# A change to a kernel

A Trainium2 kernel in Tile for eight cores. Each change is traced through the code before it is run; then its result is given, and at the end why.

## The inputs

From the reference program:

~~~python
kernel_name = 'mk_macaron_d2_jaxref_r8_dedac5'
~~~

The reference program's inputs, by name, type and shape, before any split over the cores:

~~~text
L0_attn_x: bfloat16 [16, 512, 128]
L0_attn_Wq: bfloat16 [128, 128]
L0_attn_Wk: bfloat16 [128, 32]
L0_attn_Wv: bfloat16 [128, 32]
L0_attn_Wo: bfloat16 [128, 128]
L0_ffn_Win: bfloat16 [128, 64]
L0_ffn_bin_: bfloat16 [64]
L0_ffn_W1: bfloat16 [64, 16]
L0_ffn_b1: bfloat16 [64, 16]
L0_ffn_W2: bfloat16 [64, 16]
L0_ffn_b2: bfloat16 [64]
L0_ffn_Wout: bfloat16 [64, 128]
L0_ffn_bout: bfloat16 [128]
L1_attn_W_toP: bfloat16 [128, 64]
L1_attn_W_U: bfloat16 [128, 64, 4]
L1_attn_W_F: bfloat16 [128, 64]
L1_attn_W_V: bfloat16 [64, 4]
L1_attn_W_lam: bfloat16 [64, 64]
L1_attn_B_mat: bfloat16 [64, 64]
L1_attn_C_mat: bfloat16 [64, 64]
L1_attn_W_fromP: bfloat16 [64, 128]
L1_ffn_gate_w: bfloat16 [8, 128]
L1_ffn_w1: bfloat16 [8, 128, 512]
L1_ffn_w2: bfloat16 [8, 512, 128]
~~~

## The kernel

This version passes the check below. Parts that the changes do not touch are left out, as marked.

~~~python
import numpy as np
import concourse.bass as bass
from concourse import mybir
from concourse.kernels.custom_comms.mesh import tile_mesh_allgather_device
F32 = mybir.dt.float32
F16 = mybir.dt.float16
BF = mybir.dt.bfloat16
AF = mybir.ActivationFunctionType
OP = mybir.AluOpType
AX = mybir.AxisListType
P = 128
NB = 2
NIT = 5
def input_shard_spec():
    return {"L0_attn_x": (("core_a", "core_b", "hbm"), None, None)}
def _consts():
    p = np.arange(P)
    t = np.arange(512, dtype=np.float32)
    inv = 1.0 / 10000.0 ** (np.arange(4, dtype=np.float32) / 4.0)
    fr = t[None, :] * inv[(p % 8) % 4][:, None]
    ident = np.eye(P)
    upper = (p[:, None] < p[None, :]).astype(np.float32)
    ones = np.ones((P, P))
    iota1 = np.tile(np.repeat(np.arange(1, P + 1), 2)[None, :], (P, 1))
# ... lines 25 to 30 left out
    hm = ((p[:, None] % 32) // 8 == np.arange(4)[None, :]).astype(np.float32)
    gm = (p[:, None] // 32 == np.arange(4)[None, :]).astype(np.float32)
    grid = (p[:, None] // 8) * 16.0 ** (-np.arange(1, NIT + 1))[None, :]
    f = np.concatenate([hm, np.full((P, 4), -0.5), gm, grid], axis=1).astype(np.float32)
    return h, f
def kernel(tc, ins, outs):
    nc = tc.nc
# ... lines 38 to 40 left out
    cf_d = nc.inline_tensor(cf, name="constf")
    with (
        nc.allow_low_precision("fp16 operands"),
        tc.sbuf_pool(name="w", bufs=1) as wp,
        tc.sbuf_pool(name="wk0", bufs=1) as wk0,
        tc.sbuf_pool(name="wk1", bufs=1) as wk1,
        tc.psum_pool(name="sc", bufs=2) as psc,
        tc.psum_pool(name="acc0", bufs=2) as pacc0,
        tc.psum_pool(name="acc1", bufs=2) as pacc1,
    ):
        wks = [wk0, wk1]
        paccs = [pacc0, pacc1]
        pacc = pacc0
        X = [wp.tile([P, 4, P], F32, name=f"X{n}") for n in range(NB)]
        xin = [wp.tile([P, 4, P], BF, name=f"xin{n}") for n in range(NB)]
        CH = wp.tile([P, 1664], F16, name="CH")
        REP = wp.tile([64, 1024], F16, name="REP")
        CF = wp.tile([P, cf.shape[1]], F32, name="CF")
        def xload(n, eng):
            eng.dma_start(out=xin[n][:], in_=ins["L0_attn_x"][n].rearrange("(p b) d -> p b d", b=4))
# ... lines 61 to 65 left out
        ones = CH[:, 256:384]
        iota2 = CH[:, 384:640]
        cosT = CH[:, 640:1152]
        sinT = CH[:, 1152:1664]
# ... lines 70 to 73 left out
        BK = wp.tile([P, 136], F16, name="BK")
        def load(name, shape, src, eng=None):
            t = wp.tile(shape, BF, name=name)
            (eng or nc.sync).dma_start(out=t[:], in_=src)
            return t
        I = ins
# ... lines 80 to 97 left out
        WU = load("WU", [P, 64, 4], I["L1_attn_W_U"][:, :, :])
        WVb = load("WVb", [P, 64, 4], I["L1_attn_W_V"][:, :].flatten().partition_broadcast(P).rearrange("p (a b) -> p a b", b=4))
        Wlam = wp.tile([P, 64], BF, name="Wlam")
# ... lines 101 to 104 left out
        w1 = wp.tile([P, 8, 512], BF, name="w1")
        w2 = wp.tile([P, 32, P], BF, name="w2")
        nc.sync.dma_start(out=BK[:], in_=ch_d[:, 2688:2824])
        WF = load("WF", [P, 64], I["L1_attn_W_F"][:, :])
        for g in range(4):
            nc.sync.dma_start(out=w1[:, 2 * g:2 * g + 2, :], in_=I["L1_ffn_w1"][2 * g:2 * g + 2].rearrange("e d f -> d e f"))
        for g in range(4):
            nc.sync.dma_start(out=w2[:, 8 * g:8 * g + 8, :], in_=I["L1_ffn_w2"][2 * g:2 * g + 2].rearrange("e (t p) d -> p (e t) d", p=P))
        tok = {}
        free = {}
        def vc(n, mode=1, ptr=0):
            return (64 + n / mode + 59 * ptr) / 960
        def ac(n, ps=1, ptr=0):
            return ((61 if ps else 112) + n + 112 * ptr) / 1200
        def gc(n):
            return 0.13 + n / 1000
        def mm(n, k=1):
            return k * max(0.03, n / 1950)
        class Ring:
            def __init__(self, name, pool, n):
                self.name, self.pool, self.n, self.i = name, pool, n, 0
            def get(self, shape, dt, name):
                k = (self.name, self.i % self.n)
                self.i += 1
                return self.pool.tile(shape, dt, name=name, tag=self.name), k
        class Strm:
            def __init__(self, sid, gen, prio):
                self.sid, self.gen, self.prio = sid, gen, prio
                self.op = next(gen)
        def key(sid, d):
            return d if isinstance(d, tuple) else (sid, d)
        def prio(s):
            return s.prio + (1.5 if s.sid == 0 and ("g", "exp0") in tok else 0.0)
        def merge(streams):
            streams = list(streams)
            while streams:
                best = None
                for s in streams:
                    engs, cost, deps, outs_ = s.op
                    if not isinstance(cost, tuple):
                        cost = (cost,) * len(engs)
                    rdy = 0.0
                    ok = True
                    for d in deps:
                        k = key(s.sid, d)
                        if k not in tok:
                            if len(k) == 2 and isinstance(k[0], str) and k[0] != "g":
                                continue
                            ok = False
                            break
                        rdy = max(rdy, tok[k])
                    if not ok:
                        continue
                    for e, c in zip(engs, cost):
                        st = max(rdy, free.get(e, 0.0))
                        sc = st + prio(s) + (c if len(engs) > 1 else 0) * 0.5
                        if best is None or sc < best[0]:
                            best = (sc, s, e, st, c, outs_)
                assert best is not None, [(s.sid, s.op) for s in streams]
                _, s, e, st, c, outs_ = best
                free[e] = st + c
                for o in outs_:
                    tok[key(s.sid, o)] = st + c + (0.2 if e != "G" else 0.15)
                try:
                    s.op = s.gen.send(e)
                except StopIteration:
                    streams.remove(s)
        ENG = {"V": nc.vector, "A": nc.scalar, "G": nc.gpsimd}
        rsc = Ring("sc", psc, 2)
        racc = [Ring("acc", paccs[0], 2), Ring("acc", paccs[1], 2)]
        racc[0].name, racc[1].name = "acc0", "acc1"
        def copy(e, out, in_):
            if e == "A":
                nc.scalar.copy(out=out, in_=in_)
            else:
                ENG[e].tensor_copy(out=out, in_=in_)
        W = {}
        def g(name):
            return ("g", name)
        def prepF():
            A = W["A"] = wp.tile([P, 64, 16], F16, name="A")
            yield "V", 1.1, [g("W1b")], [g("A")]
            nc.vector.tensor_tensor(out=A[:], in0=Win[:].unsqueeze(2).broadcast_to([P, 64, 16]),
                                    in1=W1b[:].rearrange("p (m h) -> p m h", h=16), op=OP.mult)
            bias8 = wp.tile([8, 2, P], F32, name="bias8")
            yield "G", 0.4, [g("small")], ["b0"]
            nc.gpsimd.tensor_tensor(out=bias8[:, 0, :].rearrange("p (m h) -> p m h", h=16),
                                    in0=bin8[:].unsqueeze(2).broadcast_to([8, 8, 16]),
                                    in1=W18[:].rearrange("p (m h) -> p m h", h=16), op=OP.mult)
            yield "G", 0.4, ["b0"], ["b1"]
            nc.gpsimd.tensor_tensor(out=bias8[:, 0, :], in0=bias8[:, 0, :], in1=b18[:], op=OP.add)
            yield "G", 0.2, [g("small")], ["b2"]
            nc.gpsimd.tensor_scalar(out=bias8[:, 1, :], in0=W28[:], scalar1=0.5, scalar2=None, op0=OP.mult)
            i32f = wp.tile([8, 8], F32, name="i32f")
            yield "G", 0.1, [g("CH")], ["i32"]
            nc.gpsimd.tensor_copy(out=i32f[:], in_=ident[0:8, 0:8])
            pb, kb = racc[0].get([P, 16], F32, "pb")
            yield "P", 0.3, ["b1", "b2", "i32", kb], ["pb"]
            nc.tensor.transpose(pb[:, 0:8], bias8[:, 0, :], i32f[:])
            nc.tensor.transpose(pb[:, 8:16], bias8[:, 1, :], i32f[:])
            fcol = W["fcol"] = wp.tile([P, 16], F32, name="fcol")
            yield "V", vc(16), ["pb"], [g("fcol"), kb]
            nc.vector.tensor_copy(out=fcol[:], in_=pb[:])
            pr, kr = racc[0].get([1, P], F32, "pr")
            yield "P", 0.1, [g("small"), kr], ["pr"]
            nc.tensor.matmul(pr[:], lhsT=b2c[:], rhs=Wout[:], start=True, stop=True)
            brow = W["brow"] = wp.tile([1, 4, P], F16, name="brow")
            brf = wp.tile([1, P], F32, name="brf")
            yield "V", vc(128), ["pr"], ["brf", kr]
            nc.vector.tensor_tensor(out=brf[:], in0=pr[:], in1=bout[:], op=OP.add)
            yield "G", gc(512), ["brf"], [g("brow")]
            nc.gpsimd.tensor_scalar(out=brow[:], in0=brf[:].unsqueeze(1).broadcast_to([1, 4, P]), scalar1=0.5, scalar2=None, op0=OP.mult)
            W2o = W["W2o"] = wp.tile([P, 8, P], F16, name="W2o")
            for hf in range(2):
                pw, kw = racc[0].get([P, 4, P], F32, "pw")
                yield "P", 0.4, [g("REP"), kw], ["pw"]
                for j in range(4):
                    c = 4 * hf + j
                    nc.tensor.matmul(pw[:, j, :], lhsT=REP[:, c * P:(c + 1) * P], rhs=Wout[:], start=True, stop=True, skip_group_check=True)
                yield "V", vc(512), ["pw", g("fcol")], [g("W2o"), kw]
                nc.vector.tensor_tensor(out=W2o[:, 4 * hf:4 * hf + 4, :], in0=pw[:],
                                        in1=fcol[:, 8 + 4 * hf:12 + 4 * hf].unsqueeze(2).broadcast_to([P, 4, P]), op=OP.mult)
        def prepA():
            yield "G", 0.33, [g("Wq")], []
            Wqr = W["Wqr"] = wp.tile([P, 16, 8], BF, name="Wqr")
            nc.gpsimd.tensor_scalar(out=Wqr[:, :, 0:4], in0=Wq[:, :, 4:8], scalar1=-1.0, scalar2=None, op0=OP.mult)
            yield "G", 0.18, [], []
            nc.gpsimd.tensor_copy(out=Wqr[:, :, 4:8], in_=Wq[:, :, 0:4])
            Wkp = W["Wkp"] = wp.tile([P, 4, 4, 8], BF, name="Wkp")
            yield "G", 0.23, [], ["wkp"]
            nc.gpsimd.tensor_copy(out=Wkp[:], in_=Wk[:].unsqueeze(2).broadcast_to([P, 4, 4, 8]))
            Wkr = W["Wkr"] = wp.tile([P, 16, 8], BF, name="Wkr")
            Wkp16 = Wkp[:].rearrange("p a b c -> p (a b) c")
            yield "G", 0.33, ["wkp"], []
            nc.gpsimd.tensor_scalar(out=Wkr[:, :, 0:4], in0=Wkp16[:, :, 4:8], scalar1=-1.0, scalar2=None, op0=OP.mult)
            yield "G", 0.18, ["wkp"], [g("WA")]
            nc.gpsimd.tensor_copy(out=Wkr[:, :, 4:8], in_=Wkp16[:, :, 0:4])
            id32 = W["id32"] = wp.tile([P, P], F32, name="id32")
            yield "G", 0.26, [], [g("id32")]
            nc.gpsimd.tensor_copy(out=id32[:], in_=ident)
            gwh = wp.tile([8, P], F16, name="gwh")
# ... lines 246 to 250 left out
            gT = W["gT"] = wp.tile([P, 8], F16, name="gT")
            yield "V", vc(8), ["pg2"], [g("gT"), k]
            nc.vector.tensor_copy(out=gT[:], in_=pg2[:])
            WtF = W["WtF"] = wp.tile([P, 2, 64], F16, name="WtF")
            tmpU = wp.tile([P, 64, 4], F32, name="tmpU")
            yield "G", 0.63, [g("WU")], ["tmpU"]
            nc.gpsimd.tensor_tensor(out=tmpU[:], in0=WU[:], in1=WVb[:], op=OP.mult)
            sU = wp.tile([P, 64], F32, name="sU")
# ... lines 259 to 267 left out
            lamb = W["lamb"] = wp.tile([P, 1], F32, name="lamb")
            yield "V", vc(1), ["pl"], [g("lamb"), k]
            nc.vector.tensor_scalar(out=lamb[64:128, :], in0=pl[64:128, :], scalar1=0.25, scalar2=None, op0=OP.mult)
            identb = wp.tile([64, 64], BF, name="identb")
# ... lines 272 to 276 left out
            CT = wp.tile([64, 64], BF, name="CT")
# ... lines 278 to 282 left out
            WH = W["WH"] = wp.tile([P, P], F16, name="WH")
# ... lines 284 to 287 left out
        def chain(n):
# ... lines 289 to 291 left out
            VAn = wk.tile([P, 4, 4, 9], F16, name="VA")
            yield "G", 0.1, [], []
            nc.gpsimd.memset(VAn[:, :, :, 8:9], 1.0)
            def lnorm(perm=False):
                st = wk.tile([P, 4, 6], F32, name="st")
                mv = wk.tile([P, 4, 2], F32, name="mv")
                x = src[0]
                for b in range(4):
                    yield "V", 0.2, ["X"], []
                    nc.vector.bn_stats(out=st[:, b, :], in_=x[:, b, :])
                for b in range(4):
                    yield "V", 0.075, [], ["mv"]
                    nc.vector.bn_aggr(out=mv[:, b, :], in_=st[:, b, :])
                ve = wk.tile([P, 4], F32, name="ve")
                rs = wk.tile([P, 4], F32, name="rs")
                yield "V", 0.07, [], ["ve"]
                nc.vector.tensor_scalar(out=ve[:], in0=mv[:, :, 1], scalar1=1e-5, scalar2=None, op0=OP.add)
                yield "G", 1.0, ["ve"], ["rs"]
                nc.gpsimd.tensor_tensor(out=rs[:], in0=ve[:], in1=mhalf, op=OP.pow)
                xn = wk.tile([P, 4, P], F16, name="xn")
                pt, k = ra.get([P, 4, P], F16, "pt")
                for b in range(4):
                    yield "V", 0.256, ["rs", "mv"], ["xn"]
                    nc.vector.tensor_scalar(out=xn[:, b, :], in0=x[:, b, :], scalar1=mv[:, b, 0:1],
                                            scalar2=rs[:, b:b + 1], op0=OP.subtract, op1=OP.mult)
                    yield "P", 0.09, ["xn", k], ["pt"]
                    nc.tensor.transpose(pt[:, b, :], xn[:, b, :], ident)
                xnT = wk.tile([P, 512], F16, name="xnT")
                e = yield "VA", (vc(512, 2), ac(512)), ["pt"], ["xnT", k]
                if perm:
                    copy(e, xnT[:].rearrange("d (p b) -> d p b", b=4), pt[:].rearrange("d b p -> d p b"))
                else:
                    copy(e, xnT[:], pt[:].rearrange("p b d -> p (b d)"))
                return xn, xnT
            def resid(po, k):
                yield "V", vc(512), ["po"], ["X", k]
                nc.vector.tensor_tensor(out=Xn[:], in0=po[:], in1=src[0][:], op=OP.add)
                src[0] = Xn
            def ffn():
                xn, xnT = yield from lnorm()
                A, fcol, W2o, brow = (W.get(q) for q in ("A", "fcol", "W2o", "brow"))
                H = wk.tile([P, 8, 512], F16, name="H", tag="Hh")
                po = None
                def down(c):
                    for b in range(4):
                        nc.tensor.matmul(po[:, b, :], lhsT=H[:, c, b * P:(b + 1) * P], rhs=W["W2o"][:, c, :], start=False,
                                         stop=(c == 7 and b == 3), skip_group_check=True)
                for c in range(8):
                    ph, k = rf.get([P, 512], F32, "ph") if False else rsc.get([P, 512], F32, "ph")
                    yield "P", mm(512), ["xnT", g("A"), k], ["ph%d" % c]
                    nc.tensor.matmul(ph[:], lhsT=W["A"][:].rearrange("p m h -> p (m h)")[:, c * P:(c + 1) * P], rhs=xnT[:], start=True, stop=True)
                    e = yield "VA", (vc(512, 1, 1), ac(512, 1, 1)), ["ph%d" % c, g("fcol")], ["H%d" % c, k]
                    fc = W["fcol"]
                    if e == "V":
                        nc.vector.tensor_scalar(out=H[:, c, :], in0=ph[:], scalar1=fc[:, c:c + 1], scalar2=0.0, op0=OP.add, op1=OP.max)
                    else:
                        nc.scalar.activation(out=H[:, c, :], in_=ph[:], func=AF.Relu, bias=fc[:, c:c + 1])
                    if c == 1:
                        po, kp = ra.get([P, 4, P], F32, "po")
                        yield "P", mm(512), [g("brow"), kp], []
                        nc.tensor.matmul(po[:].rearrange("p b d -> p (b d)"), lhsT=ones[0:1, :], rhs=W["brow"][:].rearrange("p b d -> p (b d)"),
                                         start=True, stop=False, skip_group_check=True)
                    if c >= 2:
                        yield "P", mm(128, 4), ["H%d" % (c - 2), g("W2o")], []
                        down(c - 2)
                yield "P", mm(128, 4), ["H6"], []
                down(6)
                yield "P", mm(128, 4), ["H7"], ["po"]
                down(7)
                yield from resid(po, kp)
            def attn():
                xn, xnT = yield from lnorm(True)
                pv, kv = ra.get([P, 4, 32], F32, "pv")
                yield "P", 0.2, ["xnT", kv], ["pv"]
                for b in range(4):
                    nc.tensor.matmul(pv[:, b, :], lhsT=xnT[:, b * P:(b + 1) * P], rhs=Wv[:], start=True, stop=True, skip_group_check=True)
                QG = wk.tile([P, 4, 512], F16, name="QG")
                KX = wk.tile([P, 4, 512], F16, name="KX")
                for nm in ("k", "q"):
                    p0, k = rsc.get([P, 2, 512], F32, "pq")
                    yield "P", mm(512, 2), ["xnT", g("WA"), k], ["pq" + nm]
                    wa = Wq[:].rearrange("p a b -> p (a b)") if nm == "q" else W["Wkp"][:].rearrange("p a b c -> p (a b c)")
                    wb = W["Wqr" if nm == "q" else "Wkr"]
                    nc.tensor.matmul(p0[:, 0, :], lhsT=wa, rhs=xnT[:], start=True, stop=True, skip_group_check=True)
                    nc.tensor.matmul(p0[:, 1, :], lhsT=wb[:].rearrange("p a b -> p (a b)"), rhs=xnT[:], start=True, stop=True, skip_group_check=True)
                    t1 = wk.tile([P, 512], F16, name="t1" + nm)
                    t2 = wk.tile([P, 512], F16, name="t2" + nm)
                    yield "V", vc(512), ["pq" + nm, g("cos")], []
                    nc.vector.tensor_tensor(out=t1[:], in0=p0[:, 0, :], in1=cosT, op=OP.mult)
                    yield "V", vc(512), [], ["t" + nm, k]
                    nc.vector.tensor_tensor(out=t2[:], in0=p0[:, 1, :], in1=sinT, op=OP.mult)
                    r = wk.tile([P, 512], F16, name="r" + nm)
                    yield "V", vc(512, 2), ["t" + nm], ["r" + nm]
                    nc.vector.tensor_tensor(out=r[:], in0=t1[:], in1=t2[:], op=OP.add)
                    dst, msk = (QG, gmask) if nm == "q" else (KX, hmask)
                    for i in range(4):
                        e = yield "VA", (0.263, ac(512, 0, 1)), ["r" + nm], [nm + str(i)]
                        if e == "V":
                            nc.vector.tensor_scalar(out=dst[:, i, :], in0=r[:], scalar1=msk[:, i:i + 1], scalar2=None, op0=OP.mult)
                        else:
                            nc.scalar.activation(out=dst[:, i, :], in_=r[:], func=AF.Copy, scale=msk[:, i:i + 1])
                yield "V", vc(128), ["pv"], ["VA", kv]
                nc.vector.tensor_copy(out=VAn[:, :, :, 0:8], in_=pv[:].rearrange("p b (c e) -> p b c e", e=8))
                rec = wk.tile([P, 4, 16], F32, name="rec")
                yn = wk.tile([P, 4, 4, 4, 8], F16, name="yn")
                work = []
                for cp in range(2):
                    for i in range(4):
                        for tl in ([(0, 512)], [(1, 384)], [(2, 256), (3, 128)]):
                            work.append((cp, i, tl))
                Ys = {}
                pend = []
                def pv_(item):
                    cp, i, tl, pe, idx = item
                    if cp not in Ys:
                        Ys[cp] = ra.get([P, 4, 2, 4, 9], F32, "Y") + (True,)
                    Y, ky, st = Ys[cp]
                    nmm = sum(2 * (4 - kb) for kb, _ in tl)
                    yield "P", nmm * 0.04, ["pm%d" % (idx % 4), "VA", ky], ["Y%d" % cp, "pe%d" % (idx % 4)]
                    for cc in range(2):
                        c = 2 * cp + cc
                        off = 0
                        for kb, w in tl:
                            for qb in range(kb, 4):
                                nc.tensor.matmul(Y[:, qb, cc, i, :], lhsT=pe[:, cc, off + (qb - kb) * P:off + (qb - kb + 1) * P],
                                                 rhs=VAn[:, kb, c, :], start=st, stop=False, skip_group_check=True)
                                st = False
                            off += w
                    Ys[cp] = (Y, ky, False)
                    if idx in (11, 23):
                        yield "V", vc(32 * 8), ["Y%d" % cp], ["rec"]
                        nc.vector.reciprocal(out=rec[:, :, 8 * cp:8 * cp + 8].rearrange("p b (c i) -> p b c i", i=4), in_=Y[:, :, :, :, 8])
                        for b in range(4):
                            yield "V", vc(64), ["rec"], ["yn", ky]
                            nc.vector.tensor_tensor(out=yn[:, b, 2 * cp:2 * cp + 2], in0=Y[:, b, :, :, 0:8],
                                                    in1=rec[:, b, 8 * cp:8 * cp + 8].rearrange("p (c i) -> p c i", i=4).unsqueeze(3).broadcast_to([P, 2, 4, 8]), op=OP.mult)
                for idx, (cp, i, tl) in enumerate(work):
                    ps, k = rsc.get([P, 2, 512], F32, "ps")
                    tot = sum(w for _, w in tl)
                    d = ["k%d" % i, "q%d" % (2 * cp), "q%d" % (2 * cp + 1), k]
                    if n == 1:
                        d.append(g("exp0"))
                    yield "P", mm(tot, 2), d, ["ps"]
                    for cc in range(2):
                        c = 2 * cp + cc
                        off = 0
                        for kb, w in tl:
                            nc.tensor.matmul(ps[:, cc, off:off + w], lhsT=KX[:, i, kb * P:(kb + 1) * P],
                                             rhs=QG[:, c, kb * P:512], start=True, stop=True, skip_group_check=True)
                            off += w
                    pe = wk.tile([P, 2, 512], BF, name="pe", bufs=4)
                    yield "A", ac(2 * tot), ["ps", "pe%d" % (idx % 4)] if idx >= 4 else ["ps"], ["ex", k] + ([g("exp%d" % n)] if idx == 22 else [])
                    nc.scalar.activation(out=pe[:, :, 0:tot], in_=ps[:, :, 0:tot], func=AF.Exp, scale=8 ** -0.5)
                    nb = len(tl)
                    pv4 = pe[:].rearrange("p c (b q) -> p c b q", q=256)[:, :, 0:nb, 0:P]
                    yield "G", 0.1 + 0.256 * nb, ["ex"], ["pm%d" % (idx % 4)]
# ... lines 448 to 458 left out
                yT = wk.tile([P, P, 4], F16, name="yT")
# ... lines 460 to 463 left out
                for b in range(4):
                    nc.tensor.matmul(po[:, b, :], lhsT=yT[:, :, b], rhs=Wo[:], start=True, stop=True, skip_group_check=True)
                yield from resid(po, k)
            def scan():
                xn, xnT = yield from lnorm(True)
                p0, k0 = ra.get([P, 512], F32, "ptf")
                yield "P", mm(512), ["xnT", g("WtF"), k0], ["p0"]
                nc.tensor.matmul(p0[:], lhsT=W["WtF"][:].rearrange("p a b -> p (a b)"), rhs=xnT[:], start=True, stop=True)
                TS = wk.tile([P, 512], F16, name="TS")
                th = wk.tile([P, 512], F16, name="th")
                yield "A", ac(512), ["p0"], ["th"]
                nc.scalar.activation(out=th[64:128, :], in_=p0[64:128, :], func=AF.Tanh, scale=0.5)
                yield "V", vc(512), ["p0"], ["tt", k0]
                nc.vector.tensor_copy(out=TS[0:64, :], in_=p0[0:64, :])
                pu, k = rsc.get([P, 2, 512], F32, "pu")
                yield "P", mm(512), ["th", k], ["pl"]
                nc.tensor.matmul(pu[64:128, 0, :], lhsT=Wlam[64:128, :], rhs=th[64:128, :], start=True, stop=True, skip_group_check=True)
                yield "P", mm(512), ["tt"], ["pu"]
                nc.tensor.matmul(pu[64:128, 1, :], lhsT=Bm[:], rhs=TS[0:64, :], start=True, stop=True, skip_group_check=True)
                lam = wk.tile([P, 512], F32, name="lam")
                yield "A", ac(512, 1, 1), ["pl", g("lamb")], ["l0"]
                nc.scalar.activation(out=lam[64:128, :], in_=pu[64:128, 0, :], func=AF.Tanh, scale=0.25, bias=W["lamb"][64:128, :])
                yield "V", vc(512, 2), ["l0"], ["lam"]
                nc.vector.tensor_scalar(out=lam[64:128, :], in0=lam[64:128, :], scalar1=0.5, scalar2=0.5, op0=OP.mult, op1=OP.add)
                yield "V", 1.12, ["lam", "pu"], ["s", k]
                nc.vector.tensor_tensor_scan(out=TS[64:128, :], data0=lam[64:128, :], data1=pu[64:128, 1, :], initial=0.0,
                                             op0=OP.mult, op1=OP.add)
                po, k = ra.get([P, 4, P], F32, "po")
                yield "P", mm(128, 4), ["s", g("WH"), g("WH2"), k], ["po"]
                for b in range(4):
                    nc.tensor.matmul(po[:, b, :], lhsT=TS[:].rearrange("r (p b) -> r p b", b=4)[:, :, b], rhs=W["WH"][:], start=True, stop=True, skip_group_check=True)
                yield from resid(po, k)
            def moe():
# ... lines 497 to 501 left out
                mx = wk.tile([P, 4], F32, name="mx")
                yield "V", vc(32), ["pg"], ["mx"]
                nc.vector.tensor_reduce(out=mx[:], in_=pg[:], axis=AX.X, op=OP.max)
                es = wk.tile([P, 4, 8], F32, name="es")
                yield "V", vc(32), ["mx"], ["es", k]
                nc.vector.tensor_tensor(out=es[:], in0=pg[:], in1=mx[:].unsqueeze(2).broadcast_to([P, 4, 8]), op=OP.subtract)
                tz = wk.tile([P, 4, 8], F32, name="tz")
                yield "A", ac(32, 0), ["es"], ["tz"]
                nc.scalar.activation(out=tz[:], in_=es[:], func=AF.Tanh, scale=0.5)
                dz = wk.tile([P, 4, 8], F32, name="dz")
# ... lines 512 to 515 left out
                ez = wk.tile([P, 4, 8], F32, name="ez")
                yield "V", vc(32), ["dz"], ["ez"]
                nc.vector.scalar_tensor_tensor(out=ez[:], in0=tz[:], scalar=1.0, in1=dz[:], op0=OP.add, op1=OP.mult)
                sm = wk.tile([P, 4], F32, name="sm")
# ... lines 520 to 523 left out
                ppr = wk.tile([P, 4, 16, 8], F32, name="ppr")
# ... lines 525 to 529 left out
                p16 = wk.tile([P, 4, 8], F16, name="p16")
# ... lines 531 to 539 left out
                for it in range(NIT):
                    if it:
                        tht = wk.tile([P, 1], F32, name="thr", bufs=2)
# ... lines 543 to 545 left out
                    junk = wk.tile([P, 512], BF, name="junk")
                    cnt = wk.tile([P, 1], F32, name="cnt", bufs=2)
                    yield "V", vc(512, 1, 1), (["thr"] if it else ["pR"]), ["cnt"] + ([k] if it == NIT - 1 else [])
                    nc.vector.tensor_scalar(out=junk[:], in0=pR[:], scalar1=thr, scalar2=0.0, op0=OP.is_ge, op1=OP.add, accum_out=cnt[:])
                    ge = wk.tile([P, 1], BF, name="ge", bufs=2)
# ... lines 551 to 556 left out
                m = wk.tile([P, 4, 8], F16, name="m")
                yield "V", vc(32), ["lo"], ["m", kl]
                nc.vector.tensor_tensor(out=m[:], in0=pp, in1=plo[:, 8:16].unsqueeze(1).broadcast_to([P, 4, 8]), op=OP.is_ge)
                mf = m[:].rearrange("p b e -> p (b e)")
                pcs, k = ra.get([P, 32], F32, "pcs")
                yield "P", 0.15, ["m", k], ["pcs"]
                nc.tensor.matmul(pcs[:], lhsT=upper, rhs=mf, start=True, stop=False, skip_group_check=True)
                for s in range(1, 4):
                    nc.tensor.matmul(pcs[:, 8 * s:32], lhsT=ones, rhs=mf[:, 0:32 - 8 * s], start=False, stop=(s == 3), skip_group_check=True)
                slot = wk.tile([P, 32], F16, name="slot")
                yield "V", vc(32), ["pcs"], ["slot", k]
                nc.vector.scalar_tensor_tensor(out=slot[:], in0=pcs[:], scalar=1.0, in1=mf, op0=OP.add, op1=OP.mult)
                S = wk.tile([P, 4, 4, P, 2], F16, name="S")
                ST = wk.tile([P, 4, 8, P], F16, name="ST")
                xs = wk.tile([P, 8, P], F16, name="xs")
                pxs = [ra.get([P, 512], F32, "px") for _ in range(2)]
                def tst(b):
                    pst, ks = rsc.get([P, 8, P], F16, "pst")
                    yield "P", mm(128, 8), ["S%d" % b, ks], ["pst"]
                    for e8 in range(8):
                        nc.tensor.transpose(pst[:, e8, :], S[:, b, e8 // 2, :, e8 % 2], ident)
                    e = yield "VA", (vc(1024, 2), ac(1024)), ["pst"], ["ST", ks]
                    copy(e, ST[:, b], pst[:])
                for b in range(4):
                    yield "V", vc(1024, 2), ["slot"], ["S%d" % b]
                    nc.vector.tensor_tensor(out=S[:, b], in0=iota2.rearrange("p (j k) -> p j k", k=2).unsqueeze(1).broadcast_to([P, 4, P, 2]),
                                            in1=slot[:, 8 * b:8 * b + 8].rearrange("p (q k) -> p q k", k=2).unsqueeze(2).broadcast_to([P, 4, P, 2]),
                                            op=OP.is_equal)
                    for hf in range(2):
                        yield "P", mm(512), ["S%d" % b, pxs[hf][1]], ["px%d" % hf]
                        nc.tensor.matmul(pxs[hf][0][:], lhsT=xn[:, b, :], rhs=S[:, b, 2 * hf:2 * hf + 2].rearrange("p q j k -> p (q j k)"),
                                         start=(b == 0), stop=(b == 3))
                for hf in range(2):
                    e = yield "VA", (vc(512), ac(512)), ["px%d" % hf], ["xs%d" % hf, pxs[hf][1]]
                    copy(e, xs[:, 4 * hf:4 * hf + 4, :].rearrange("p (q k) j -> p q k j", k=2),
                         pxs[hf][0][:].rearrange("p (q j k) -> p q k j", k=2, j=P))
                y = wk.tile([P, 8, P], F16, name="y")
                hT = wk.tile([P, 8, 512], F16, name="hT", tag="Hh")
                gv = wk.tile([P, 8], F32, name="gv")
                def up(e2):
                    ph, kk = rsc.get([P, 2, 512], F32, "ph")
                    yield "P", mm(128, 8), ["xs%d" % (e2 // 2), kk, g("exp1")], ["ph"]
                    for j in range(2):
                        e = 2 * e2 + j
                        for ft in range(4):
                            nc.tensor.matmul(ph[:, j, ft * P:(ft + 1) * P], lhsT=w1[:, e, ft * P:(ft + 1) * P], rhs=xs[:, e, :],
                                             start=True, stop=True, skip_group_check=True)
                    yield "A", ac(1024), ["ph"], ["h%d" % e2, kk]
                    nc.scalar.activation(out=hT[:, 2 * e2:2 * e2 + 2, :], in_=ph[:], func=AF.Gelu)
                def dn(py, e2):
                    for j in range(2):
                        e = 2 * e2 + j
                        for ft in range(4):
                            nc.tensor.matmul(py[:, e % 4, :], lhsT=hT[:, e, ft * P:(ft + 1) * P], rhs=w2[:, 4 * e + ft, :],
                                             start=(ft == 0), stop=(ft == 3), skip_group_check=True)
                yield from up(0)
                yield from tst(0)
# ... lines 614 to 641 left out
                def scat(e):
                    for b in range(4):
                        nc.tensor.matmul(po[:, b, :], lhsT=ST[:, b, e, :], rhs=y[:, e, :], start=started[0], stop=(e == 7 and b == 3),
                                         skip_group_check=True)
                        started[0] = False
                for e in range(4):
                    yield "P", mm(128, 4), ["y0", "ST", kp], []
                    scat(e)
                yield "P", mm(128, 8), ["h3"], ["py"]
                dn(py, 3)
                yield "V", vc(512), ["py"], ["y1", ky]
                nc.vector.tensor_tensor(out=y[:, 4:8, :], in0=py[:], in1=gv[:, 4:8].unsqueeze(2).broadcast_to([P, 4, P]), op=OP.mult)
                for e in range(4, 8):
                    yield "P", mm(128, 4), ["y1"], ["po"]
                    scat(e)
                return po, kp
            yield from ffn()
            yield from attn()
            yield from ffn()
            po, k = yield from moe()
            yield from resid(po, k)
            yield from scan()
            po, k = yield from moe()
            mine = wp.tile([P, 512], BF, name=f"mine{n}")
            yield "V", vc(512), ["po"], [k, "mine"]
            nc.vector.tensor_tensor(out=mine[:].rearrange("p (b d) -> p b d", d=P), in0=po[:], in1=Xn[:], op=OP.add)
            every = wp.tile([P, 8, 512], BF, name=f"every{n}")
            yield "G", 0.1, ["mine"], []
            tile_mesh_allgather_device(tc, every[:], mine[:], "R p f -> S p R f", replica_groups=[list(range(8))])
            ov = out[:, :, :].rearrange("(r n) (p b) d -> n p r b d", n=2, b=4)
            for r in range(8):
                nc.sync.dma_start(out=ov[n][:, r], in_=every[:, r, :].rearrange("p (b d) -> p b d", d=P))
        for nm, t in (("W1b", 4.5), ("small", 5.0), ("CH", 3.5), ("REP", 6.0), ("cos", 8.0), ("Wq", 9.0), ("gw", 11.0), ("WU", 12.0), ("BK", 16.0)):
            tok[g(nm)] = t
        tok[(0, "X")] = 2.5
        tok[(1, "X")] = 7.0
        ET = mybir.EngineType
# ... lines 679 to 681 left out
~~~

## The check

Each version is built for the chip and then run in the instruction-level simulator with its race detector on. The run must end, and the outputs must be finite and agree with the reference within bounds. A version can fail by a data race, a semaphore race, a deadlock, NaN or inf, wrong values, a read of memory that it has not written, or a refusal by the build. The simulator fills memory that was never written with NaN and refuses most reads of bytes that still belong to an earlier tile. Tile gives a tile its slot at its first write; tiles of one tag take their slots in the order in which the code first writes them, while other ready work may be reordered; a deadlock over slots is found when the kernel is built.

## Change 1, to the kernel above

~~~diff
--- before.py
+++ after.py
@@ -44,9 +44,9 @@
         tc.sbuf_pool(name="w", bufs=1) as wp,
         tc.sbuf_pool(name="wk0", bufs=1) as wk0,
         tc.sbuf_pool(name="wk1", bufs=1) as wk1,
-        tc.psum_pool(name="sc", bufs=2) as psc,
-        tc.psum_pool(name="acc0", bufs=2) as pacc0,
-        tc.psum_pool(name="acc1", bufs=2) as pacc1,
+        tc.psum_pool(name="sc", bufs=1) as psc,
+        tc.psum_pool(name="acc0", bufs=1) as pacc0,
+        tc.psum_pool(name="acc1", bufs=1) as pacc1,
     ):
         wks = [wk0, wk1]
         paccs = [pacc0, pacc1]
@@ -122,11 +122,14 @@
             return k * max(0.03, n / 1950)
         class Ring:
             def __init__(self, name, pool, n):
-                self.name, self.pool, self.n, self.i = name, pool, n, 0
-            def get(self, shape, dt, name):
-                k = (self.name, self.i % self.n)
-                self.i += 1
-                return self.pool.tile(shape, dt, name=name, tag=self.name), k
+                self.name, self.pool, self.n, self.i, self.gen = name, pool, n, 0, {}
+            def get(self, shape, dt, name, at=None):
+                if at is None:
+                    at = self.i % self.n
+                    self.i += 1
+                gen = self.gen.get(at, 0)
+                self.gen[at] = gen + 1
+                return self.pool.tile(shape, dt, name=name, tag="%s%d" % (self.name, at)), (self.name, at, gen)
         class Strm:
             def __init__(self, sid, gen, prio):
                 self.sid, self.gen, self.prio = sid, gen, prio
@@ -134,7 +137,7 @@
         def key(sid, d):
             return d if isinstance(d, tuple) else (sid, d)
         def prio(s):
-            return s.prio + (1.5 if s.sid == 0 and ("g", "exp0") in tok else 0.0)
+            return s.prio + (0.3 if s.sid == 0 and ("g", "exp0") in tok else 0.0)
         def merge(streams):
             streams = list(streams)
             while streams:
@@ -147,16 +150,18 @@
                     ok = True
                     for d in deps:
                         k = key(s.sid, d)
+                        if len(k) == 3:
+                            if k[2] == 0:
+                                continue
+                            k = (k[0], k[1], k[2] - 1)
                         if k not in tok:
-                            if len(k) == 2 and isinstance(k[0], str) and k[0] != "g":
-                                continue
                             ok = False
                             break
                         rdy = max(rdy, tok[k])
                     if not ok:
                         continue
                     for e, c in zip(engs, cost):
-                        st = max(rdy, free.get(e, 0.0))
+                        st = max(rdy, free.get(e, 0.0) if e != "N" else 0.0)
                         sc = st + prio(s) + (c if len(engs) > 1 else 0) * 0.5
                         if best is None or sc < best[0]:
                             best = (sc, s, e, st, c, outs_)
@@ -198,14 +203,16 @@
             i32f = wp.tile([8, 8], F32, name="i32f")
             yield "G", 0.1, [g("CH")], ["i32"]
             nc.gpsimd.tensor_copy(out=i32f[:], in_=ident[0:8, 0:8])
-            pb, kb = racc[0].get([P, 16], F32, "pb")
+            yield "N", 0.0, ["b1", "b2", "i32"], []
+            pb, kb = rsc.get([P, 16], F32, "pb")
             yield "P", 0.3, ["b1", "b2", "i32", kb], ["pb"]
             nc.tensor.transpose(pb[:, 0:8], bias8[:, 0, :], i32f[:])
             nc.tensor.transpose(pb[:, 8:16], bias8[:, 1, :], i32f[:])
             fcol = W["fcol"] = wp.tile([P, 16], F32, name="fcol")
             yield "V", vc(16), ["pb"], [g("fcol"), kb]
             nc.vector.tensor_copy(out=fcol[:], in_=pb[:])
-            pr, kr = racc[0].get([1, P], F32, "pr")
+            yield "N", 0.0, [g("small")], []
+            pr, kr = rsc.get([1, P], F32, "pr")
             yield "P", 0.1, [g("small"), kr], ["pr"]
             nc.tensor.matmul(pr[:], lhsT=b2c[:], rhs=Wout[:], start=True, stop=True)
             brow = W["brow"] = wp.tile([1, 4, P], F16, name="brow")
@@ -216,12 +223,13 @@
             nc.gpsimd.tensor_scalar(out=brow[:], in0=brf[:].unsqueeze(1).broadcast_to([1, 4, P]), scalar1=0.5, scalar2=None, op0=OP.mult)
             W2o = W["W2o"] = wp.tile([P, 8, P], F16, name="W2o")
             for hf in range(2):
-                pw, kw = racc[0].get([P, 4, P], F32, "pw")
+                yield "N", 0.0, [g("REP")], []
+                pw, kw = rsc.get([P, 4, P], F32, "pw")
                 yield "P", 0.4, [g("REP"), kw], ["pw"]
                 for j in range(4):
                     c = 4 * hf + j
                     nc.tensor.matmul(pw[:, j, :], lhsT=REP[:, c * P:(c + 1) * P], rhs=Wout[:], start=True, stop=True, skip_group_check=True)
-                yield "V", vc(512), ["pw", g("fcol")], [g("W2o"), kw]
+                yield "V", vc(512), ["pw", g("fcol")], [kw] + ([g("W2o")] if hf else [])
                 nc.vector.tensor_tensor(out=W2o[:, 4 * hf:4 * hf + 4, :], in0=pw[:],
                                         in1=fcol[:, 8 + 4 * hf:12 + 4 * hf].unsqueeze(2).broadcast_to([P, 4, P]), op=OP.mult)
         def prepA():
@@ -327,7 +335,7 @@
                 yield "V", vc(512), ["po"], ["X", k]
                 nc.vector.tensor_tensor(out=Xn[:], in0=po[:], in1=src[0][:], op=OP.add)
                 src[0] = Xn
-            def ffn():
+            def ffn(own=False):
                 xn, xnT = yield from lnorm()
                 A, fcol, W2o, brow = (W.get(q) for q in ("A", "fcol", "W2o", "brow"))
                 H = wk.tile([P, 8, 512], F16, name="H", tag="Hh")
@@ -336,21 +344,21 @@
                     for b in range(4):
                         nc.tensor.matmul(po[:, b, :], lhsT=H[:, c, b * P:(b + 1) * P], rhs=W["W2o"][:, c, :], start=False,
                                          stop=(c == 7 and b == 3), skip_group_check=True)
+                po, kp = ra.get([P, 4, P], F32, "po")
+                yield "P", mm(512), [g("brow"), kp], []
+                nc.tensor.matmul(po[:].rearrange("p b d -> p (b d)"), lhsT=ones[0:1, :], rhs=W["brow"][:].rearrange("p b d -> p (b d)"),
+                                 start=True, stop=False, skip_group_check=True)
                 for c in range(8):
-                    ph, k = rf.get([P, 512], F32, "ph") if False else rsc.get([P, 512], F32, "ph")
+                    yield "N", 0.0, ["xnT", g("A")], []
+                    ph, k = ra.get([P, 512], F32, "ph", (kp[1] + 1) % 2) if own else rsc.get([P, 512], F32, "ph")
                     yield "P", mm(512), ["xnT", g("A"), k], ["ph%d" % c]
                     nc.tensor.matmul(ph[:], lhsT=W["A"][:].rearrange("p m h -> p (m h)")[:, c * P:(c + 1) * P], rhs=xnT[:], start=True, stop=True)
-                    e = yield "VA", (vc(512, 1, 1), ac(512, 1, 1)), ["ph%d" % c, g("fcol")], ["H%d" % c, k]
+                    e = yield "V" if own else "VA", (vc(512, 1, 1), ac(512, 1, 1)), ["ph%d" % c, g("fcol")], ["H%d" % c, k]
                     fc = W["fcol"]
                     if e == "V":
                         nc.vector.tensor_scalar(out=H[:, c, :], in0=ph[:], scalar1=fc[:, c:c + 1], scalar2=0.0, op0=OP.add, op1=OP.max)
                     else:
                         nc.scalar.activation(out=H[:, c, :], in_=ph[:], func=AF.Relu, bias=fc[:, c:c + 1])
-                    if c == 1:
-                        po, kp = ra.get([P, 4, P], F32, "po")
-                        yield "P", mm(512), [g("brow"), kp], []
-                        nc.tensor.matmul(po[:].rearrange("p b d -> p (b d)"), lhsT=ones[0:1, :], rhs=W["brow"][:].rearrange("p b d -> p (b d)"),
-                                         start=True, stop=False, skip_group_check=True)
                     if c >= 2:
                         yield "P", mm(128, 4), ["H%d" % (c - 2), g("W2o")], []
                         down(c - 2)
@@ -365,21 +373,24 @@
                 yield "P", 0.2, ["xnT", kv], ["pv"]
                 for b in range(4):
                     nc.tensor.matmul(pv[:, b, :], lhsT=xnT[:, b * P:(b + 1) * P], rhs=Wv[:], start=True, stop=True, skip_group_check=True)
+                yield "V", vc(128), ["pv"], ["VA", kv]
+                nc.vector.tensor_copy(out=VAn[:, :, :, 0:8], in_=pv[:].rearrange("p b (c e) -> p b c e", e=8))
                 QG = wk.tile([P, 4, 512], F16, name="QG")
                 KX = wk.tile([P, 4, 512], F16, name="KX")
                 for nm in ("k", "q"):
-                    p0, k = rsc.get([P, 2, 512], F32, "pq")
-                    yield "P", mm(512, 2), ["xnT", g("WA"), k], ["pq" + nm]
+                    pa, ka = ra.get([P, 512], F32, "pqa")
+                    pb_, kb = ra.get([P, 512], F32, "pqb")
+                    yield "P", mm(512, 2), ["xnT", g("WA"), ka, kb], ["pq" + nm]
                     wa = Wq[:].rearrange("p a b -> p (a b)") if nm == "q" else W["Wkp"][:].rearrange("p a b c -> p (a b c)")
                     wb = W["Wqr" if nm == "q" else "Wkr"]
-                    nc.tensor.matmul(p0[:, 0, :], lhsT=wa, rhs=xnT[:], start=True, stop=True, skip_group_check=True)
-                    nc.tensor.matmul(p0[:, 1, :], lhsT=wb[:].rearrange("p a b -> p (a b)"), rhs=xnT[:], start=True, stop=True, skip_group_check=True)
+                    nc.tensor.matmul(pa[:], lhsT=wa, rhs=xnT[:], start=True, stop=True, skip_group_check=True)
+                    nc.tensor.matmul(pb_[:], lhsT=wb[:].rearrange("p a b -> p (a b)"), rhs=xnT[:], start=True, stop=True, skip_group_check=True)
                     t1 = wk.tile([P, 512], F16, name="t1" + nm)
                     t2 = wk.tile([P, 512], F16, name="t2" + nm)
-                    yield "V", vc(512), ["pq" + nm, g("cos")], []
-                    nc.vector.tensor_tensor(out=t1[:], in0=p0[:, 0, :], in1=cosT, op=OP.mult)
-                    yield "V", vc(512), [], ["t" + nm, k]
-                    nc.vector.tensor_tensor(out=t2[:], in0=p0[:, 1, :], in1=sinT, op=OP.mult)
+                    yield "V", vc(512), ["pq" + nm, g("cos")], [ka]
+                    nc.vector.tensor_tensor(out=t1[:], in0=pa[:], in1=cosT, op=OP.mult)
+                    yield "V", vc(512), [], ["t" + nm, kb]
+                    nc.vector.tensor_tensor(out=t2[:], in0=pb_[:], in1=sinT, op=OP.mult)
                     r = wk.tile([P, 512], F16, name="r" + nm)
                     yield "V", vc(512, 2), ["t" + nm], ["r" + nm]
                     nc.vector.tensor_tensor(out=r[:], in0=t1[:], in1=t2[:], op=OP.add)
@@ -390,8 +401,6 @@
                             nc.vector.tensor_scalar(out=dst[:, i, :], in0=r[:], scalar1=msk[:, i:i + 1], scalar2=None, op0=OP.mult)
                         else:
                             nc.scalar.activation(out=dst[:, i, :], in_=r[:], func=AF.Copy, scale=msk[:, i:i + 1])
-                yield "V", vc(128), ["pv"], ["VA", kv]
-                nc.vector.tensor_copy(out=VAn[:, :, :, 0:8], in_=pv[:].rearrange("p b (c e) -> p b c e", e=8))
                 rec = wk.tile([P, 4, 16], F32, name="rec")
                 yn = wk.tile([P, 4, 4, 4, 8], F16, name="yn")
                 work = []
@@ -426,11 +435,11 @@
                             nc.vector.tensor_tensor(out=yn[:, b, 2 * cp:2 * cp + 2], in0=Y[:, b, :, :, 0:8],
                                                     in1=rec[:, b, 8 * cp:8 * cp + 8].rearrange("p (c i) -> p c i", i=4).unsqueeze(3).broadcast_to([P, 2, 4, 8]), op=OP.mult)
                 for idx, (cp, i, tl) in enumerate(work):
+                    tot = sum(w for _, w in tl)
+                    d = ["k%d" % i, "q%d" % (2 * cp), "q%d" % (2 * cp + 1)]
+                    yield "N", 0.0, d + ([g("exp0")] if n == 1 else []), []
                     ps, k = rsc.get([P, 2, 512], F32, "ps")
-                    tot = sum(w for _, w in tl)
-                    d = ["k%d" % i, "q%d" % (2 * cp), "q%d" % (2 * cp + 1), k]
-                    if n == 1:
-                        d.append(g("exp0"))
+                    d.append(k)
                     yield "P", mm(tot, 2), d, ["ps"]
                     for cc in range(2):
                         c = 2 * cp + cc
@@ -475,6 +484,7 @@
                 nc.scalar.activation(out=th[64:128, :], in_=p0[64:128, :], func=AF.Tanh, scale=0.5)
                 yield "V", vc(512), ["p0"], ["tt", k0]
                 nc.vector.tensor_copy(out=TS[0:64, :], in_=p0[0:64, :])
+                yield "N", 0.0, ["th", "tt"], []
                 pu, k = rsc.get([P, 2, 512], F32, "pu")
                 yield "P", mm(512), ["th", k], ["pl"]
                 nc.tensor.matmul(pu[64:128, 0, :], lhsT=Wlam[64:128, :], rhs=th[64:128, :], start=True, stop=True, skip_group_check=True)
@@ -571,6 +581,7 @@
                 xs = wk.tile([P, 8, P], F16, name="xs")
                 pxs = [ra.get([P, 512], F32, "px") for _ in range(2)]
                 def tst(b):
+                    yield "N", 0.0, ["S%d" % b], []
                     pst, ks = rsc.get([P, 8, P], F16, "pst")
                     yield "P", mm(128, 8), ["S%d" % b, ks], ["pst"]
                     for e8 in range(8):
@@ -594,6 +605,7 @@
                 hT = wk.tile([P, 8, 512], F16, name="hT", tag="Hh")
                 gv = wk.tile([P, 8], F32, name="gv")
                 def up(e2):
+                    yield "N", 0.0, ["xs%d" % (e2 // 2), g("exp1")], []
                     ph, kk = rsc.get([P, 2, 512], F32, "ph")
                     yield "P", mm(128, 8), ["xs%d" % (e2 // 2), kk, g("exp1")], ["ph"]
                     for j in range(2):
@@ -657,7 +669,7 @@
                 return po, kp
             yield from ffn()
             yield from attn()
-            yield from ffn()
+            yield from ffn(n == 0)
             po, k = yield from moe()
             yield from resid(po, k)
             yield from scan()
~~~

### Trace

1. Hunks in order.
 - The three PSUM pools go from `bufs=2` to `bufs=1`.
 - `Ring.get` gives each slot its own tag (`"%s%d"`), takes an optional slot `at`, and returns a key (name, slot, generation).
 - `prio` drops from 1.5 to 0.3.
 - `merge` makes generation g wait for the token of g-1, and adds a pseudo-engine "N".
 - `prepF` takes pb, pr and pw from `rsc` instead of `racc[0]`, and `W2o` is announced only at hf=1.
 - `ffn` takes po before the loop. With `own`, ph comes from the chain's other acc slot and V alone evacuates it.
 - `attn` copies VA at once, and pq becomes two one-bank acc tiles.
 - The `ps`, `pu`, `pst` and `up` gets come after an "N" yield.
 - Chain 0's second ffn is `own`.
 Partly left out: `_consts`, `attn`, `prepA` and pieces of `moe`; nothing is assumed of those lines.

2. Does PSUM still fit? The tags are sc0, sc1, acc00, acc01, acc10 and acc11, one slot each. The largest printed sc tile is [P,2,512] F32, 4096 bytes or two banks, so sc takes 4 banks. The printed acc tiles are at most 2048 bytes: po is 4·128·4 = 2048, Y is 4·2·4·9·4 = 1152, and pqa and pqb are 2048 each. That gives 4+2+2 = 8 banks, and the Trainium skill's PSUM page states eight per partition. It fits exactly. The old split of pq kept `[:, 0, :]` and `[:, 1, :]` in separate banks; the new one uses two tiles of one bank each, so each matmul still stays inside a bank.

3. Are the key lengths consistent in `merge`? Ring keys have length 3; `g(...)` keys and `(sid, d)` keys have length 2. Only `len(k) == 3` is shifted to generation g-1, and generation 0 is skipped. Outputs store the unshifted key through `tok[key(s.sid, o)]`, so releasing (sc,0,0) is what (sc,0,1) waits for. Ring names are overwritten to "acc0" and "acc1" before any get. The `Ring.gen` dictionary and `Strm.gen` are on different classes.

4. Does "N" run? `engs="N"` and cost 0.0 becomes a one-tuple. `st` is rdy, `free["N"]` is set but not used, there are no outputs, and the send passes in "N", which is discarded. No instruction follows before the next get. For `"V" if own else "VA"` the conditional binds tighter than the comma. zip stops at the single character, so e is "V" and the `tensor_scalar` branch runs.

5. Can the merge starve, ending in its assertion? The suspect is fcol. Suppose ffn of chain 0 holds sc0 and chain 1 holds sc1, both waiting for `g("fcol")`, while pb waits for a slot. In the new code each ffn first yields `"P", mm(512), [g("brow"), kp]`. In `prepF` brow comes after fcol and after pr, so no ffn takes an sc slot before fcol and brow are out. pb takes sc0 gen 0 and pr sc1 gen 0, barring hidden gets. The cycle cannot form.

6. Next pw, which competes with ph. `down` needs `g("W2o")`, waited on from c=2. At that yield ph2 has already yielded its evacuation with output k, so the ffn holds no sc slot. pw's deps are REP and fcol, both available, and its release follows at once on V. With the token at hf=1 only, `down` is emitted after both halves of `W2o` have been written. This closes.

7. exp0 and exp1 next. Chain 1's ps get is preceded by `yield "N", 0.0, d + ([g("exp0")] if n == 1 else [])`, so no slot is reserved while chain 0 still needs one. Likewise `up` waits for xs and exp1 before the get. Chain 0's second ffn is `own` and takes nothing from sc. Its tst comes after `up(0)` and holds one slot, which its own copy releases. In attn, ps idx 0, 12 and 23 each take one sc slot and release it at the exp. No printed stream takes a second sc tile while one is unreleased.

8. The `own` slot arithmetic. Let lnorm's pt take acc slot s; po then takes 1-s and `self.i` advances twice. ph uses `(kp[1]+1) % 2` = s. For c=0 the previous generation is pt, released with xnT. For c=1 it is ph0, released by the V evacuation; c=7 waits on ph6. The next normal get, in moe, also lands on s and waits for ph7. po on 1-s is released by `resid`. `get` with `at` leaves `self.i` alone, but generations are counted per slot, so order is kept. The printed `prepF` no longer uses `racc[0]`.

9. attn slots: pt at s, pv at 1-s, pqa(k) at s, pqb(k) at 1-s. pqb waits for kv, and the VA copy with output kv now comes before it; left where it was, this would have been a cycle, and the move removes it. For q, pqa waits for ka of k and pqb for kb of k, both emitted. Y0 and Y1 take s and 1-s afterwards. The name kb is reused by `for kb, w in tl` only after its last use. `"VA"` still precedes every `pv_`.

10. Tile's own order. Within one slot the printed chain releases at the last accessor: pu at "s", p0 at "tt" after "th", pcs at "slot". Y is the exception: ky is announced after the first of four `yn` writes. The next get on that ring by the same chain follows all four in program order. If a hidden `prepA` write came between them, the V reads still do not depend on it, and Tile orders the slot by its accessors. No wait cycle comes from it as long as no V instruction that waits for that write, or for PE work behind it, is emitted ahead of the remaining reads.

11. Accumulation. po gets `start=True` over all 512 columns from the brow matmul, which moves before the ph loop; the `down` matmuls follow with `start=False`. The Trainium skill says `first_mm` clears the whole 2 KiB bank on the quadrants written; ph, pqa and pw are in other banks while po lives, so no bit of po is cleared. The pb transposes and the pr matmul write every byte later read from them.

12. Operands. V reads pa with cosT and pb_ with sinT, one PSUM input each, which the PSUM page allows. GpSimd gets no PSUM operand. The `own` evacuation is an existing V form. `W["brow"]`, `W["A"]` and `W["fcol"]` are read after their tokens. Tile supplies the semaphores, so no hand-written wait is lost.

13. Weighing: no printed fault stands. The remaining risk is a hidden ring get whose release is missing, now that the merge is strict, or a hidden hold across streams. The riskiest new access is `own`'s ph in the slot beside po; `(kp[1] + 1) % 2` with the generation dependency closes it. The forecast is a pass.

Verdict before the run: it passes the check (chance of passing: 85 in 100).

### Result

The version passed the check.

## Why change 1 passed

A near version read memory that it had not written, or went out of bounds:

~~~text
concourse.bass_interp.WorkerFailure: Worker process crashed during simulation: 1 (exit code 1), 2 (exit code 1), 3 (exit code 1), 4 (exit code 1), 5 (exit code 1), 6 (exit code 1), 7 (exit code 1), 8 (exit code 1)
Worker 1 raised RuntimeError: Attempt to read data for sbuf tensor W2o_250 (id: 58) accessed memory that's uninitialized
(The other workers' errors are in this exception's `raised`, and on stderr.)
~~~

From that version to this one:

~~~diff
--- before.py
+++ after.py
@@ -204,5 +204,6 @@
             yield "G", 0.1, [g("CH")], ["i32"]
             nc.gpsimd.tensor_copy(out=i32f[:], in_=ident[0:8, 0:8])
-            pb, kb = racc[0].get([P, 16], F32, "pb")
+            yield "N", 0.0, ["b1", "b2", "i32"], []
+            pb, kb = rsc.get([P, 16], F32, "pb")
             yield "P", 0.3, ["b1", "b2", "i32", kb], ["pb"]
             nc.tensor.transpose(pb[:, 0:8], bias8[:, 0, :], i32f[:])
@@ -211,5 +212,6 @@
             yield "V", vc(16), ["pb"], [g("fcol"), kb]
             nc.vector.tensor_copy(out=fcol[:], in_=pb[:])
-            pr, kr = racc[0].get([1, P], F32, "pr")
+            yield "N", 0.0, [g("small")], []
+            pr, kr = rsc.get([1, P], F32, "pr")
             yield "P", 0.1, [g("small"), kr], ["pr"]
             nc.tensor.matmul(pr[:], lhsT=b2c[:], rhs=Wout[:], start=True, stop=True)
@@ -222,10 +224,11 @@
             W2o = W["W2o"] = wp.tile([P, 8, P], F16, name="W2o")
             for hf in range(2):
-                pw, kw = racc[0].get([P, 4, P], F32, "pw")
+                yield "N", 0.0, [g("REP")], []
+                pw, kw = rsc.get([P, 4, P], F32, "pw")
                 yield "P", 0.4, [g("REP"), kw], ["pw"]
                 for j in range(4):
                     c = 4 * hf + j
                     nc.tensor.matmul(pw[:, j, :], lhsT=REP[:, c * P:(c + 1) * P], rhs=Wout[:], start=True, stop=True, skip_group_check=True)
-                yield "V", vc(512), ["pw", g("fcol")], [g("W2o"), kw]
+                yield "V", vc(512), ["pw", g("fcol")], [kw] + ([g("W2o")] if hf else [])
                 nc.vector.tensor_tensor(out=W2o[:, 4 * hf:4 * hf + 4, :], in0=pw[:],
                                         in1=fcol[:, 8 + 4 * hf:12 + 4 * hf].unsqueeze(2).broadcast_to([P, 4, P]), op=OP.mult)
~~~

The easiest place to break is `W2o`, written in two halves: hf=0 fills `W2o[:, 0:4, :]`, hf=1 fills `W2o[:, 4:8, :]`. `down(c)` reads `W["W2o"][:, c, :]` for c from 0 to 7, and the merge emits it only once `g("W2o")` is in `tok`. This version outputs that token only through `([g("W2o")] if hf else [])`, so every `down` follows both writes in program order, the order from which Tile derives its dependencies.

The near version announced `[g("W2o"), kw]` at hf=0 as well. From then on `down(4)` to `down(7)` could be emitted before the hf=1 write. A read emitted before its writer does not wait for it, and the simulator reports such a read of `W2o`: "sbuf tensor W2o_250 ... uninitialized".

What delayed hf=1 there is likely the slot. `pw` came from `racc[0]`, presumably the ring `ra` from which chain 0's ffn takes `po` (the lines that bind `ra` are left out), and `po` is released only in `resid`, after `down(7)`. `rsc` removes that wait. The early token also stands in the original kernel; there a ring key had no generation, so hf=1 was likely emitted early enough. The rule comes from the code and the message.

On a chip. No chip run of this version is shown, and a pass in the simulator leaves that open.

The trace in hindsight. The forecast was right. Step 6 decided it: "With the token at hf=1 only, `down` is emitted after both halves of `W2o` have been written", and the near run shows what happens without that ordering. Step 13 still named `own`'s ph as the riskiest access.

Step 7 is false in "so no slot is reserved while chain 0 still needs one": `exp0` is output at idx 22, `work` holds 2·4·3 = 24 items, so chain 0's idx 23 still needs a slot. It is harmless, since chain 1 frees its own slot at its exp.

Step 8's next moe get rests on left-out lines, as does step 5's "barring hidden gets". The result settles the doubt in step 13 about a hidden unreleased ring get.

To carry over. When a hand-written merge decides program order and a tensor that another stream reads is filled in several pieces under one ready token, check that this token is output only with the last piece, above all when a change makes the slot waits between the pieces stricter.
